# A change to a kernel

A Trainium2 kernel in Tile for eight cores. Each change is traced through the code before it is run; then its result is given, and at the end why.

## The inputs

From the reference program:

~~~python
kernel_name = 'mk_recurrent_d2_jaxref_r8_68408b'
~~~

The reference program's inputs, by name, type and shape, before any split over the cores:

~~~text
L0_attn_x: bfloat16 [1, 2048, 128]
L0_attn_kernel: bfloat16 [3, 16, 128, 64]
L0_attn_WO: bfloat16 [1, 1024, 128]
L0_ffn_W1: bfloat16 [512, 128]
L0_ffn_b1: bfloat16 [512]
L0_ffn_W2: bfloat16 [128, 512]
L0_ffn_b2: bfloat16 [128]
L1_attn_qkv_w: bfloat16 [3072, 128]
L1_attn_out_w: bfloat16 [128, 1024]
L1_attn_bias_p: bfloat16 [16, 1, 1]
L1_attn_bias_a: bfloat16 [16, 1, 1]
L1_attn_rope_freqs: bfloat16 [32]
L1_ffn_Wr: bfloat16 [128, 8]
L1_ffn_br: bfloat16 [8]
L1_ffn_ln_g: bfloat16 [128]
L1_ffn_ln_b: bfloat16 [128]
L1_ffn_W1: bfloat16 [8, 128, 512]
L1_ffn_b1: bfloat16 [8, 512]
L1_ffn_W2: bfloat16 [8, 512, 128]
L1_ffn_b2: bfloat16 [8, 128]
~~~

## The kernel

This version passes the check below. Lines that stand in the diff are not repeated here, as marked.

~~~python
import math
import concourse.bass as bass
from concourse import mybir
F32 = mybir.dt.float32
BF = mybir.dt.bfloat16
HF = mybir.dt.float16
I32 = mybir.dt.int32
AF = mybir.ActivationFunctionType
OP = mybir.AluOpType
AX = mybir.AxisListType
EPS = 1e-5
TWO_PI = 2.0 * math.pi
C1 = 6.28125
C2 = TWO_PI - C1
MAGIC = 12582912.0
PI_LO = 3.1415925
NCH = 4
GROUPS = [list(range(8))]
def input_shard_spec():
    cores = ("core_a", "core_b", "hbm")
    return {
        "L0_attn_kernel": (None, cores, None, None),
        "L1_attn_bias_p": (cores, None, None),
        "L1_attn_bias_a": (cores, None, None),
    }
def kernel(tc, ins, outs):
# ... lines 27 to 33 stand in the diff
    es = ExitStack()
    with es:
        sb = es.enter_context(tc.sbuf_pool(name="sb", bufs=1))
        wk = es.enter_context(tc.sbuf_pool(name="wk", bufs=2))
# ... lines 38 to 50 stand in the diff
                out=xt[c][:], in_=x_in[0, c * 512 : (c + 1) * 512, :].rearrange("(p a) d -> p a d", a=4)
            )
            if c == 0:
                w0 = T([128, 3, 2, 64], BF, "w0")
                nc.sync.dma_start(out=w0[:], in_=ins["L0_attn_kernel"][:].rearrange("c h m d -> m c h d"))
                prow = T([1, 4], BF, "prow")
                nc.scalar.dma_start(out=prow[:, 0:2], in_=ins["L1_attn_bias_p"][:].rearrange("h a b -> (a b) h"))
                nc.scalar.dma_start(out=prow[:, 2:4], in_=ins["L1_attn_bias_a"][:].rearrange("h a b -> (a b) h"))
                frow = T([1, 32], BF, "frow")
                nc.scalar.dma_start(out=frow[:], in_=ins["L1_attn_rope_freqs"][:].rearrange("(o f) -> o f", o=1))
        w1n = T([128, 4, 128], BF, "w1n")
        nc.sync.dma_start(out=w1n[:], in_=ins["L0_ffn_W1"][:].rearrange("(ft p) e -> p ft e", p=128))
        w2n = T([128, 512], BF, "w2n")
        nc.sync.dma_start(out=w2n[:], in_=ins["L0_ffn_W2"][:, :])
        fb1 = T([1, 512], BF, "fb1")
# ... lines 66 to 71 stand in the diff
                out=xo[64 * (c % 2) : 64 * (c % 2) + 64, c // 2, :], in_=x_in[0, bass.ds(pid * 64 + c * 512, 64), :]
            )
        qw = T([128, 3, 128], BF, "qw")
        for s in range(3):
            nc.sync.dma_start(out=qw[:, s, :], in_=ins["L1_attn_qkv_w"][bass.ds(pid * 128 + s * 1024, 128), :])
        wo0 = T([128, 8, 128], BF, "wo0")
        wo_v = ins["L0_attn_WO"][0].rearrange("(d r hl) m -> hl d r m", r=8, hl=2)
        for hl in range(2):
            nc.sync.dma_start(out=wo0[hl * 64 : (hl + 1) * 64, :, :], in_=wo_v[hl])
        ow = T([128, 1024], BF, "ow")
        nc.sync.dma_start(out=ow[:], in_=ins["L1_attn_out_w"][:, :])
        wr = T([128, 8], BF, "wr")
        nc.sync.dma_start(out=wr[:], in_=ins["L1_ffn_Wr"][:, :])
        br = T([1, 8], BF, "br")
        nc.sync.dma_start(out=br[:], in_=ins["L1_ffn_br"][:].rearrange("(o f) -> o f", o=1))
        gb = T([1, 256], BF, "gb")
        nc.sync.dma_start(out=gb[:, 0:128], in_=ins["L1_ffn_ln_g"][:].rearrange("(o f) -> o f", o=1))
        nc.sync.dma_start(out=gb[:, 128:256], in_=ins["L1_ffn_ln_b"][:].rearrange("(o f) -> o f", o=1))
        mw1 = T([128, 8, 512], BF, "mw1")
        nc.sync.dma_start(out=mw1[:], in_=ins["L1_ffn_W1"][:].rearrange("e d f -> d e f"))
        mb1 = T([8, 512], BF, "mb1")
        nc.sync.dma_start(out=mb1[:], in_=ins["L1_ffn_b1"][:, :])
        mw2 = T([128, 4, 8, 128], BF, "mw2")
        for ft in range(4):
            nc.sync.dma_start(
                out=mw2[:, ft], in_=ins["L1_ffn_W2"][:, ft * 128 : (ft + 1) * 128, :].rearrange("e p d -> p e d")
            )
# ... lines 99 to 120 stand in the diff
        G.iota(posa_i[:, 0:32], pattern=[[64, 32]], base=0, channel_multiplier=0)
# ... lines 122 to 167 stand in the diff
        V0 = T([128, 16, 2, 65], HF, "V0")
# ... lines 169 to 183 stand in the diff
                V.bn_stats(out=st[:], in_=xt[c][:, a, :])
# ... lines 185 to 213 stand in the diff
            tmp = wk.tile([128, 2], F32, name="tern_tmp")
            V.tensor_copy(out=abh[:, 0:1], in_=ab[:])
            V.tensor_sub(out=tmp[:, 0:1], in0=ab[:], in1=abh[:, 0:1])
# ... lines 217 to 222 stand in the diff
            th = wk.tile([128, 2], F32, name="tern_th")
# ... lines 224 to 264 stand in the diff
                    f = 2 * k + j
# ... lines 266 to 272 stand in the diff
                    PE.matmul(py[:, 0:128], lhsT=hT[:, f, b * 128 : (b + 1) * 128], rhs=w2T[:, f, :], start=(f == 0), stop=False)
# ... lines 274 to 280 stand in the diff
        wrf = T([128, 8], F32, "wrf")
        brf = T([1, 8], F32, "brf")
        gcol = T([128, 2], F32, "gcol")
        iota8 = T([128, 8], F32, "iota8")
        sel = T([8, 8, 128], BF, "sel")
        Cc = T([128, 2048], F32, "Cc")
        Ss = T([128, 2048], F32, "Ss")
        def l1_weights():
            pt = misc(BF)
            for s in range(3):
                PE.transpose(pt[:, s * 128 : (s + 1) * 128], qw[:, s, :], identb[:])
            V.tensor_copy(out=qwT[:], in_=pt[:, 0:384].rearrange("m (s f) -> m s f", s=3))
            v4 = pt[:, 0:256].rearrange("m (s h two d) -> m (s h) two d", s=2, h=2, two=2)
# ... lines 294 to 311 stand in the diff
            for q in range(4):
                V.tensor_scalar(out=ssin[q * 32 : (q + 1) * 32], in0=sc_t[q * 32 : (q + 1) * 32, 0], scalar1=(-1.0, 1.0)[q % 2],
                                scalar2=None, op0=OP.mult)
        def rope_tables(c):
            ca = sc_t[:, 1, 8 * c : 8 * c + 8].unsqueeze(2).to_broadcast([128, 8, 64])
            sa = sc_t[:, 0, 8 * c : 8 * c + 8].unsqueeze(2).to_broadcast([128, 8, 64])
            ssa = ssin[:, 8 * c : 8 * c + 8].unsqueeze(2).to_broadcast([128, 8, 64])
            cb = sc_t[:, 1, 32:96].unsqueeze(1).to_broadcast([128, 8, 64])
            sb_ = sc_t[:, 0, 32:96].unsqueeze(1).to_broadcast([128, 8, 64])
            ssb = ssin[:, 32:96].unsqueeze(1).to_broadcast([128, 8, 64])
            cs = slice(c * 512, (c + 1) * 512)
            t1 = wk.tile([128, 8, 64], F32, name="rt1")
            cv = Cc[:, cs].rearrange("p (a b) -> p a b", a=8)
            sv = Ss[:, cs].rearrange("p (a b) -> p a b", a=8)
            G.tensor_tensor(out=cv, in0=ca, in1=cb, op=OP.mult)
            G.tensor_tensor(out=t1[:], in0=sa, in1=sb_, op=OP.mult)
            G.tensor_tensor(out=cv, in0=cv, in1=t1[:], op=OP.subtract)
            t2 = wk.tile([128, 8, 64], F32, name="rt2")
            G.tensor_tensor(out=sv, in0=ssa, in1=cb, op=OP.mult)
            G.tensor_tensor(out=t2[:], in0=ca, in1=ssb, op=OP.mult)
# ... lines 332 to 351 stand in the diff
            for h in range(2):
                for qt in range(4):
                    PE.matmul(accs[h][:, qt, :], lhsT=e[:, h, qt * 128 : (qt + 1) * 128], rhs=Vm[:, t, h, :],
                              start=(t == 0 and qt == 0), stop=(t == 15 and qt == 3))
        def finish(L, qc):
# ... lines 357 to 372 stand in the diff
        shared = [t[:] for t in orecv[0] + orecv[1] + xg + fin]
        cc = es.enter_context(tc.collective(replica_groups=GROUPS, shared_outs=shared, sems=16))
        sem_i = [0]
        def a2a(dst, src):
            s = cc.sems[sem_i[0]]
            sem_i[0] += 1
            inc = cc.remote_dma_broadcast_einops(dst[:], src[:], remote_sem=s, rearrange="R p S f -> S p R f")
            cc.wait_inc(s, inc, acquire=[dst[:]])
        def ag(dst, src):
            s = cc.sems[sem_i[0]]
            sem_i[0] += 1
            inc = cc.remote_dma_broadcast_einops(dst[:], src, remote_sem=s, repeat="R p f -> S p R f")
            cc.wait_inc(s, inc, acquire=[dst[:]])
        x1 = T([128, 2, 128], F32, "x1")
        xn1 = T([128, 2, 128], F32, "xn1")
        mv1 = T([128, 2, 2], F32, "mv1")
        rs1 = T([128, 2], F32, "rs1")
        xn1T = T([128, 2, 128], F32, "xn1T")
        g1 = T([128, 2, 128], F32, "g1")
# ... lines 392 to 398 stand in the diff
        def combine0(c):
            b, rows = c // 2, slice(64 * (c % 2), 64 * (c % 2) + 64)
            pp = out_proj(0, c)
            t = wk.tile([128, 128], F32, name="cmb")
            V.tensor_mul(out=t[rows], in0=pp, in1=g0[rows, b, :])
            V.tensor_add(out=x1[rows, b, :], in0=t[rows], in1=xo[rows, b, :])
            st = wk.tile([128, 6], F32, name="st1")
            V.bn_stats(out=st[rows], in_=x1[rows, b, :])
            V.bn_aggr(out=mv1[rows, b, :], in_=st[rows])
# ... lines 408 to 448 stand in the diff
            PE.matmul(pl[:, 0:8], lhsT=onesf[:], rhs=brf[:], start=False, stop=True)
            lg = wk.tile([128, 8], F32, name="lg")
            V.tensor_copy(out=lg[:], in_=pl[:, 0:8])
# ... lines 452 to 470 stand in the diff
            V.tensor_copy(out=ohT[:], in_=po[0:8, 0:128])
            v2 = wk.tile([128, 2], F32, name="v2")
            V.tensor_mul(out=v2[:, 0:1], in0=rs1[:, b : b + 1], in1=rs1[:, b : b + 1])
# ... lines 474 to 485 stand in the diff
                for j in range(4):
# ... lines 487 to 500 stand in the diff
                for f in range(4):
                    PE.matmul(py[:], lhsT=hr[:, f, :], rhs=mw2[:, f, 4 * k : 4 * k + 4, :], start=(f == 0), stop=(f == 3))
                for j in range(4):
                    e = 4 * k + j
                    if e == 0:
                        V.tensor_scalar(out=ya[:], in0=py[:, 0:128], scalar1=oh[:, 0:1], scalar2=None, op0=OP.mult)
# ... lines 507 to 516 stand in the diff
            pp = out_proj(1, c)
            t = wk.tile([128, 128], F32, name="cmb")
            V.tensor_mul(out=t[rows], in0=pp, in1=g1[rows, b, :])
            xf = wk.tile([64, 128], BF, name="xf")
# ... lines 521 to 562 stand in the diff
~~~

## The check

Each version is built for the chip and then run in the instruction-level simulator with its race detector on. The run must end, and the outputs must be finite and agree with the reference within bounds. A version can fail by a data race, a semaphore race, a deadlock, NaN or inf, wrong values, a read of memory that it has not written, or a refusal by the build. The simulator fills memory that was never written with NaN and refuses most reads of bytes that still belong to an earlier tile. Tile gives a tile its slot at its first write; tiles of one tag take their slots in the order in which the code first writes them, while other ready work may be reordered; a deadlock over slots is found when the kernel is built.

## Change 1, to the kernel above

~~~diff
--- before.py
+++ after.py
@@ -27,7 +27,6 @@
     nc = tc.nc
     out = outs[0]
     x_in = ins["L0_attn_x"]
-    pid = nc.sync.partition_id()
     V, A, G, PE = nc.vector, nc.scalar, nc.gpsimd, nc.tensor
     fdram = nc.dram_tensor("bias_rows", [2, 4096], BF)
     from contextlib import ExitStack
@@ -38,13 +37,14 @@
         ep = es.enter_context(tc.sbuf_pool(name="ep", bufs=4))
         ps_s = es.enter_context(tc.tile_pool(name="ps_s", bufs=2, space=bass.MemoryType.PSUM))
         ps_a = es.enter_context(tc.tile_pool(name="ps_a", bufs=1, space=bass.MemoryType.PSUM))
-        ps_m = es.enter_context(tc.tile_pool(name="ps_m", bufs=2, space=bass.MemoryType.PSUM))
+        ps_m = es.enter_context(tc.tile_pool(name="ps_m", bufs=1, space=bass.MemoryType.PSUM))
+        es.enter_context(tc.manual_schedule())
         def T(shape, dt, name):
             return sb.tile(shape, dt, name=name)
-        def misc(dt=F32):
+        def misc(dt=F32, track="b"):
             if dt != F32:
-                return ps_m.tile([128, 1024], dt, name="misc_b", tag="misc")
-            return ps_m.tile([128, 512], F32, name="misc", tag="misc")
+                return ps_m.tile([128, 1024], dt, name="misc_h" + track, tag="misc" + track)
+            return ps_m.tile([128, 512], F32, name="misc" + track, tag="misc" + track)
         xt = [T([128, 4, 128], BF, f"xt{c}") for c in range(NCH)]
         for c in range(NCH):
             nc.sync.dma_start(
@@ -66,6 +66,7 @@
         nc.sync.dma_start(out=fb1[:], in_=ins["L0_ffn_b1"][:].rearrange("(o f) -> o f", o=1))
         fb2 = T([1, 128], BF, "fb2")
         nc.sync.dma_start(out=fb2[:], in_=ins["L0_ffn_b2"][:].rearrange("(o f) -> o f", o=1))
+        pid = nc.sync.partition_id()
         xo = T([128, 2, 128], BF, "xo")
         for c in range(NCH):
             nc.sync.dma_start(
@@ -99,22 +100,21 @@
         mb2 = T([8, 128], BF, "mb2")
         nc.sync.dma_start(out=mb2[:], in_=ins["L1_ffn_b2"][:, :])
         identb = T([128, 128], BF, "identb")
+        identh = T([128, 128], HF, "identh")
+        identf = T([128, 128], F32, "identf")
+        half = T([128, 16], F32, "half")
+        onesb = T([1, 256], BF, "onesb")
+        onesh = T([1, 256], HF, "onesh")
+        onesf = T([1, 128], F32, "onesf")
+        allone = T([128, 128], BF, "allone")
         V.memset(identb[:], 0.0)
+        V.memset(onesb[:], 1.0)
+        V.memset(half[:], -0.5)
+        V.memset(onesh[:], 1.0)
+        V.memset(onesf[:], 1.0)
+        V.memset(allone[:], 1.0)
         G.affine_select(out=identb[:], in_=identb[:], pattern=[[-1, 128]], base=0, channel_multiplier=1,
                         compare_op=OP.not_equal, fill=1.0)
-        identh = T([128, 128], HF, "identh")
-        V.tensor_copy(out=identh[:], in_=identb[:])
-        half = T([128, 16], F32, "half")
-        V.memset(half[:], -0.5)
-        onesb = T([1, 256], BF, "onesb")
-        V.memset(onesb[:], 1.0)
-        onesh = T([1, 256], HF, "onesh")
-        V.memset(onesh[:], 1.0)
-        onesf = T([1, 128], F32, "onesf")
-        V.memset(onesf[:], 1.0)
-        identf = T([128, 128], F32, "identf")
-        allone = T([128, 128], BF, "allone")
-        V.memset(allone[:], 1.0)
         dist_i = T([128, 32], I32, "dist_i")
         G.iota(dist_i[:], pattern=[[1, 32]], base=-2047, channel_multiplier=32)
         posa_i = T([128, 96], I32, "posa_i")
@@ -122,46 +122,46 @@
         G.iota(posa_i[:, 32:96], pattern=[[1, 64]], base=0, channel_multiplier=0)
         iota8_i = T([128, 8], I32, "iota8_i")
         G.iota(iota8_i[:], pattern=[[1, 8]], base=0, channel_multiplier=0)
-        pm = misc()
-        PE.matmul(pm[:, 0:4], lhsT=onesb[:, 0:128], rhs=prow[:], start=True, stop=True)
-        frow4 = T([1, 4, 32], BF, "frow4")
-        V.tensor_copy(out=frow4[:], in_=frow[:].unsqueeze(1).to_broadcast([1, 4, 32]))
-        PE.matmul(pm[:, 4:5], lhsT=frow4[:].rearrange("o a f -> o (a f)"), rhs=onesb[:, 0:1], start=True, stop=True)
-        pab = T([128, 8], F32, "pab")
-        V.tensor_copy(out=pab[:, 0:5], in_=pm[:, 0:5])
-        V.tensor_scalar(out=pab[:, 0:2], in0=pab[:, 0:2], scalar1=0.01, scalar2=-1.0, op0=OP.max, op1=OP.mult)
-        V.tensor_scalar(out=pab[:, 2:4], in0=pab[:, 2:4], scalar1=0.01, scalar2=None, op0=OP.max)
+        V.tensor_copy(out=identh[:], in_=identb[:])
         dist = T([128, 32], F32, "dist")
         dist_f = T([128, 32], F32, "dist_f")
         V.tensor_copy(out=dist_f[:], in_=dist_i[:])
         V.scalar_tensor_tensor(out=dist[:], in0=dist_f[:], scalar=-1.0, in1=dist_f[:], op0=OP.mult, op1=OP.max)
+        frow4 = T([1, 4, 32], BF, "frow4")
+        V.tensor_copy(out=frow4[:], in_=frow[:].unsqueeze(1).to_broadcast([1, 4, 32]))
+        pm = misc()
+        PE.matmul(pm[:, 0:4], lhsT=onesb[:, 0:128], rhs=prow[:], start=True, stop=True)
+        PE.matmul(pm[:, 4:5], lhsT=frow4[:].rearrange("o a f -> o (a f)"), rhs=onesb[:, 0:1], start=True, stop=True)
+        pab = T([128, 8], F32, "pab")
+        V.tensor_copy(out=pab[:, 4:5], in_=pm[:, 4:5])
+        V.tensor_scalar(out=pab[:, 0:4], in0=pm[:, 0:4], scalar1=0.01, scalar2=None, op0=OP.max)
         kb = T([128, 2, 32], F32, "kb")
         frw = T([128, 2, 32], BF, "frw")
         for h in range(2):
             A.activation(kb[:, h, :], dist[:], AF.Ln, scale=pab[:, 2 + h : 3 + h], bias=1.0)
+        V.tensor_scalar(out=pab[:, 0:2], in0=pab[:, 0:2], scalar1=-1.0, scalar2=None, op0=OP.mult)
         ang = T([128, 96], F32, "ang")
-        V.tensor_copy(out=ang[:], in_=posa_i[:])
-        V.tensor_scalar(out=ang[:], in0=ang[:], scalar1=pab[:, 4:5], scalar2=None, op0=OP.mult)
         rk = T([128, 2, 96], F32, "rk")
         rr = T([128, 2, 96], F32, "rr")
         sc_t = T([128, 2, 96], F32, "sc_t")
-        for k in range(2):
-            V.tensor_scalar(out=rk[:, k], in0=ang[:], scalar1=1.0 / TWO_PI, scalar2=0.25 * k, op0=OP.mult, op1=OP.add)
-        V.tensor_scalar(out=rk[:], in0=rk[:], scalar1=MAGIC, scalar2=None, op0=OP.add)
-        V.tensor_scalar(out=rk[:], in0=rk[:], scalar1=MAGIC, scalar2=None, op0=OP.subtract)
-        angb = ang[:].unsqueeze(1).to_broadcast([128, 2, 96])
-        V.scalar_tensor_tensor(out=rr[:], in0=rk[:], scalar=-C1, in1=angb, op0=OP.mult, op1=OP.add)
-        V.scalar_tensor_tensor(out=rr[:], in0=rk[:], scalar=-C2, in1=rr[:], op0=OP.mult, op1=OP.add)
-        V.tensor_scalar(out=rr[:, 1], in0=rr[:, 1], scalar1=math.pi / 2, scalar2=None, op0=OP.add)
-        V.tensor_scalar(out=rr[:], in0=rr[:], scalar1=PI_LO, scalar2=-PI_LO, op0=OP.min, op1=OP.max)
-        A.activation(sc_t[:], rr[:], AF.Sin)
-        for h in range(2):
-            A.activation(frw[:, h, :], kb[:, h, :], AF.Exp, scale=pab[:, h : h + 1])
-            nc.sync.dma_start(out=fdram[h].rearrange("(p j) -> p j", j=32), in_=frw[:, h, :])
+        def angles():
+            W = G
+            W.tensor_scalar(out=ang[:], in0=posa_i[:], scalar1=pab[:, 4:5], scalar2=None, op0=OP.mult)
+            for k in range(2):
+                W.tensor_scalar(out=rk[:, k], in0=ang[:], scalar1=1.0 / TWO_PI, scalar2=0.25 * k, op0=OP.mult, op1=OP.add)
+            W.tensor_scalar(out=rk[:], in0=rk[:], scalar1=MAGIC, scalar2=None, op0=OP.add)
+            W.tensor_scalar(out=rk[:], in0=rk[:], scalar1=MAGIC, scalar2=None, op0=OP.subtract)
+            angb = ang[:].unsqueeze(1).to_broadcast([128, 2, 96])
+            for cst in (C1, C2):
+                W.tensor_scalar(out=rr[:], in0=rk[:], scalar1=cst, scalar2=None, op0=OP.mult)
+                W.tensor_tensor(out=rk2[:], in0=(angb if cst == C1 else rk2[:]), in1=rr[:], op=OP.subtract)
+            W.tensor_scalar(out=rk2[:, 1], in0=rk2[:, 1], scalar1=math.pi / 2, scalar2=None, op0=OP.add)
+            W.tensor_scalar(out=rr[:], in0=rk2[:], scalar1=PI_LO, scalar2=-PI_LO, op0=OP.min, op1=OP.max)
+            A.activation(sc_t[:], rr[:], AF.Sin)
+            for h in range(2):
+                A.activation(frw[:, h, :], kb[:, h, :], AF.Exp, scale=pab[:, h : h + 1])
+        rk2 = T([128, 2, 96], F32, "rk2")
         TB = T([128, 2, 3968], BF, "TB")
-        for h in range(2):
-            nc.sync.dma_start(out=TB[:, h, :], in_=bass.AP(fdram, h * 4096, [[1, 128], [1, 3968]]))
-        V.tensor_copy(out=identf[:], in_=identb[:])
         xnT = T([128, 2048], HF, "xnT")
         Q0 = T([128, 2048], HF, "Q0")
         K0 = T([128, 2048], HF, "K0")
@@ -169,15 +169,13 @@
         Q1 = T([128, 2048], BF, "Q1")
         K1 = T([128, 2048], BF, "K1")
         V1 = T([128, 16, 2, 65], BF, "V1")
-        G.memset(V0[:, :, :, 64:65], 1.0)
-        G.memset(V1[:, :, :, 64:65], 1.0)
         def rstd_of(var, n, tag):
             ve = wk.tile([128, n], F32, name="ve_" + tag)
             V.tensor_scalar(out=ve[:], in0=var, scalar1=EPS, scalar2=None, op0=OP.add)
             rs = wk.tile([128, n], F32, name="rs_" + tag)
             G.tensor_tensor(out=rs[:], in0=ve[:], in1=half[:, 0:n], op=OP.pow)
             return rs
-        def l0_chunk(c):
+        def l0_norm(c):
             mv = wk.tile([128, 4, 2], F32, name="mv0")
             for a in range(4):
                 st = wk.tile([128, 6], F32, name="st0", bufs=4)
@@ -185,29 +183,32 @@
                 V.bn_aggr(out=mv[:, a, :], in_=st[:])
             rs = rstd_of(mv[:, :, 1], 4, "l0")
             xn = wk.tile([128, 4, 128], HF, name="xn0")
+            W = V if c == 0 else G
             for a in range(4):
-                V.tensor_scalar(out=xn[:, a, :], in0=xt[c][:, a, :], scalar1=mv[:, a, 0:1], scalar2=rs[:, a : a + 1],
+                W.tensor_scalar(out=xn[:, a, :], in0=xt[c][:, a, :], scalar1=mv[:, a, 0:1], scalar2=rs[:, a : a + 1],
                                 op0=OP.subtract, op1=OP.mult)
-            pt = misc(HF)
+            return xn
+        def l0_t(c, xn):
+            cs = slice(c * 512, (c + 1) * 512)
+            pt = misc(HF, "a")
             for a in range(4):
                 PE.transpose(pt[:, a * 128 : (a + 1) * 128], xn[:, a, :], identh[:])
-            cs = slice(c * 512, (c + 1) * 512)
             ev = A.copy if c == 0 else V.tensor_copy
             ev(out=xnT[:, cs].rearrange("d (p a) -> d p a", a=4),
                in_=pt[:, 0:512].rearrange("d (a p) -> d p a", a=4))
-            pq = misc()
-            PE.matmul(pq[:], lhsT=w0[:, 0], rhs=xnT[:, cs], start=True, stop=True)
-            pk = misc()
-            PE.matmul(pk[:], lhsT=w0[:, 1], rhs=xnT[:, cs], start=True, stop=True)
-            V.tensor_copy(out=Q0[:, cs], in_=pq[:])
-            ev(out=K0[:, cs], in_=pk[:])
-            pv = misc()
+        def l0_proj(c, which, track, ev):
+            cs = slice(c * 512, (c + 1) * 512)
+            p = misc(F32, track)
+            PE.matmul(p[:], lhsT=w0[:, which], rhs=xnT[:, cs], start=True, stop=True)
+            ev(out=(Q0, K0)[which][:, cs], in_=p[:])
+        def l0_v(c, track):
+            pv = misc(F32, track)
             for a in range(4):
                 PE.matmul(pv[:, a * 128 : (a + 1) * 128], lhsT=xnT[:, c * 512 + a * 128 : c * 512 + (a + 1) * 128],
                           rhs=w0[:, 2], start=True, stop=True)
             V.tensor_copy(out=V0[:, 4 * c : 4 * c + 4, :, 0:64],
                           in_=pv[:].rearrange("t (a h d) -> t a h d", a=4, h=2))
-        def ternary(src, n_elem, name):
+        def ternary(src, n_elem, wT):
             ab = wk.tile([128, 1], F32, name="tern_ab")
             V.tensor_reduce(out=ab[:], in_=src, axis=AX.X, op=OP.add, apply_absolute_value=True)
             abh = wk.tile([128, 3], BF, name="tern_abh")
@@ -217,6 +218,7 @@
             V.tensor_copy(out=abh[:, 1:2], in_=tmp[:, 0:1])
             V.tensor_sub(out=tmp[:, 1:2], in0=tmp[:, 0:1], in1=abh[:, 1:2])
             V.tensor_copy(out=abh[:, 2:3], in_=tmp[:, 1:2])
+            yield
             pt = misc()
             for k in range(3):
                 PE.matmul(pt[:, 0:1], lhsT=allone[:], rhs=abh[:, k : k + 1], start=(k == 0), stop=(k == 2))
@@ -224,41 +226,47 @@
             V.tensor_scalar(out=th[:, 0:1], in0=pt[:, 0:1], scalar1=1.0 / n_elem, scalar2=1e-8, op0=OP.mult, op1=OP.max)
             V.tensor_scalar(out=th[:, 1:2], in0=th[:, 0:1], scalar1=-0.5, scalar2=None, op0=OP.mult)
             V.tensor_scalar(out=th[:, 0:1], in0=th[:, 0:1], scalar1=0.5, scalar2=None, op0=OP.mult)
+            yield
             neg = wk.tile([128, 512], BF, name="tern_neg")
             pos = wk.tile([128, 512], BF, name="tern_pos")
             V.tensor_scalar(out=neg[:], in0=src, scalar1=th[:, 1:2], scalar2=None, op0=OP.is_lt)
             V.tensor_scalar(out=pos[:], in0=src, scalar1=th[:, 0:1], scalar2=None, op0=OP.is_gt)
             V.tensor_sub(out=pos[:], in0=pos[:], in1=neg[:])
+            yield
             pw = misc(BF)
             for k in range(4):
                 PE.transpose(pw[:, k * 128 : (k + 1) * 128], pos[:, k * 128 : (k + 1) * 128], identb[:])
-            wT = T([128, 4, 128], BF, name)
             V.tensor_copy(out=wT[:], in_=pw[:, 0:512].rearrange("e (k f) -> e k f", k=4))
-            return wT
+            yield
         g0 = T([128, 2, 128], F32, "g0")
         def silu_into(dst, z):
             th = wk.tile([128, 128], F32, name="silu_t")
             A.activation(th[:], z, AF.Tanh, scale=0.5)
             V.tensor_scalar(out=th[:], in0=th[:], scalar1=0.5, scalar2=0.5, op0=OP.mult, op1=OP.add)
             V.tensor_mul(out=dst, in0=th[:], in1=z)
+        w1T = T([128, 4, 128], BF, "w1T")
+        w2T = T([128, 4, 128], BF, "w2T")
         def ffn0():
-            w1T = ternary(w1n[:].rearrange("p f e -> p (f e)"), 65536.0, "w1T")
-            w2T = ternary(w2n[:], 65536.0, "w2T")
             mv = wk.tile([128, 2, 2], F32, name="mvo")
             for b in range(2):
                 st = wk.tile([128, 6], F32, name="sto")
                 V.bn_stats(out=st[:], in_=xo[:, b, :])
                 V.bn_aggr(out=mv[:, b, :], in_=st[:])
             rs = rstd_of(mv[:, :, 1], 2, "own")
+            yield
             xno = wk.tile([128, 2, 128], HF, name="xno")
-            pt = misc(HF)
             for b in range(2):
                 V.tensor_scalar(out=xno[:, b, :], in0=xo[:, b, :], scalar1=mv[:, b, 0:1], scalar2=rs[:, b : b + 1],
                                 op0=OP.subtract, op1=OP.mult)
+            yield
+            pt = misc(HF)
+            for b in range(2):
                 PE.transpose(pt[:, b * 128 : (b + 1) * 128], xno[:, b, :], identh[:])
             xoT = T([128, 256], HF, "xoT")
             V.tensor_copy(out=xoT[:], in_=pt[:, 0:256])
-            hT = T([128, 4, 256], HF, "hT")
+            yield
+            yield from ternary(w1n[:].rearrange("p f e -> p (f e)"), 65536.0, w1T)
+            hp = T([128, 4, 256], F32, "hp")
             for k in range(2):
                 ph = misc()
                 for j in range(2):
@@ -266,7 +274,13 @@
                     PE.matmul(ph[:, j * 256 : (j + 1) * 256], lhsT=w1T[:, f, :], rhs=xoT[:], start=True, stop=False)
                     PE.matmul(ph[:, j * 256 : (j + 1) * 256], lhsT=fb1[:, f * 128 : (f + 1) * 128], rhs=onesh[:],
                               start=False, stop=True)
-                A.activation(hT[:, 2 * k : 2 * k + 2, :], ph[:].rearrange("p (j t) -> p j t", j=2), AF.Gelu)
+                V.tensor_copy(out=hp[:, 2 * k : 2 * k + 2, :], in_=ph[:].rearrange("p (j t) -> p j t", j=2))
+                yield
+            yield
+            hT = T([128, 4, 256], HF, "hT")
+            A.activation(hT[:], hp[:], AF.Gelu)
+            yield
+            yield from ternary(w2n[:], 65536.0, w2T)
             for b in range(2):
                 py = misc()
                 for f in range(4):
@@ -274,7 +288,9 @@
                 PE.matmul(py[:, 0:128], lhsT=onesh[:, 0:128], rhs=fb2[:], start=False, stop=True)
                 z = wk.tile([128, 128], F32, name="z0")
                 V.tensor_copy(out=z[:], in_=py[:, 0:128])
+                yield
                 silu_into(g0[:, b, :], z[:])
+                yield
         qwT = T([128, 3, 128], BF, "qwT")
         qwTs = T([128, 2, 128], BF, "qwTs")
         owT = T([128, 8, 128], BF, "owT")
@@ -294,18 +310,22 @@
             o4 = qwTs[:].rearrange("m s (h two d) -> m (s h) two d", h=2, two=2)
             V.tensor_copy(out=o4[:, :, 0, :], in_=v4[:, :, 1, :])
             V.tensor_copy(out=o4[:, :, 1, :], in_=v4[:, :, 0, :])
+            yield
             for k in range(2):
                 pt = misc(BF)
                 for j in range(4):
                     PE.transpose(pt[:, j * 128 : (j + 1) * 128], ow[:, (4 * k + j) * 128 : (4 * k + j + 1) * 128], identb[:])
                 V.tensor_copy(out=owT[:, 4 * k : 4 * k + 4, :], in_=pt[:, 0:512].rearrange("f (j m) -> f j m", j=4))
+                yield
             V.tensor_copy(out=wrf[:], in_=wr[:])
             V.tensor_copy(out=brf[:], in_=br[:])
             pg = misc()
             for k in range(2):
                 PE.matmul(pg[:, k : k + 1], lhsT=gb[:, k * 128 : (k + 1) * 128], rhs=onesb[:, 0:1], start=True, stop=True)
             V.tensor_copy(out=gcol[:], in_=pg[:, 0:2])
+            yield
             V.tensor_copy(out=iota8[:], in_=iota8_i[:])
+            V.tensor_copy(out=identf[:], in_=identb[:])
             V.tensor_copy(out=sel[:], in_=identb[0:8, 0:8].unsqueeze(2).to_broadcast([8, 8, 128]))
         ssin = T([128, 96], F32, "ssin")
         def rope_prep():
@@ -332,20 +352,31 @@
             G.tensor_tensor(out=sv, in0=sv, in1=t2[:], op=OP.add)
         accs = [None, None]
         Rall = T([128, 8, 2, 4], F32, "Rall")
-        def unit(L, qc, t):
-            Qm, Km, Vm = (Q0, K0, V0) if L == 0 else (Q1, K1, V1)
+        def score(u):
+            L, qc, t = u
+            Qm, Km = (Q0, K0) if L == 0 else (Q1, K1)
             s = ps_s.tile([128, 2, 512], F32, name="score")
             for h in range(2):
                 hp = slice(h * 64, (h + 1) * 64)
                 PE.matmul(s[:, h, :], lhsT=Km[hp, t * 128 : (t + 1) * 128], rhs=Qm[hp, qc * 512 : (qc + 1) * 512],
                           start=True, stop=True)
-            e = ep.tile([128, 2, 512], HF if L == 0 else BF, name=f"e{L}", tag="e", bufs=6)
+            return s
+        def expo(u, s):
+            L = u[0]
+            e = ep.tile([128, 2, 512], HF if L == 0 else BF, name=f"e{L}", tag="e", bufs=5)
             A.activation(e[:], s[:], AF.Exp, scale=(1.0 / 65536.0 if L == 0 else 0.125))
-            if L == 1:
-                e2 = ep.tile([128, 2, 512], BF, name="em", bufs=6)
-                x0 = qc * 512 - t * 128 + 1920
-                V.tensor_tensor(out=e2[:], in0=e[:], in1=TB[:, :, x0 : x0 + 512], op=OP.mult)
-                e = e2
+            return e
+        def biased(u, e):
+            L, qc, t = u
+            if L == 0:
+                return e
+            e2 = ep.tile([128, 2, 512], BF, name="em", bufs=5)
+            x0 = qc * 512 - t * 128 + 1920
+            V.tensor_tensor(out=e2[:], in0=e[:], in1=TB[:, :, x0 : x0 + 512], op=OP.mult)
+            return e2
+        def av(u, e):
+            L, qc, t = u
+            Vm = V0 if L == 0 else V1
             if t == 0:
                 accs[0] = ps_a.tile([128, 4, 65], F32, name="acc0")
                 accs[1] = ps_a.tile([128, 4, 65], F32, name="acc1")
@@ -357,16 +388,18 @@
             dt, ident = (HF, identh) if L == 0 else (BF, identb)
             on = wk.tile([128, 4, 128], dt, name=f"on{L}")
             for h in range(2):
+                V.reciprocal(out=Rall[:, 4 * L + qc, h, :], in_=accs[h][:, :, 64])
+            for h in range(2):
                 R = Rall[:, 4 * L + qc, h, :]
-                V.reciprocal(out=R, in_=accs[h][:, :, 64])
                 V.tensor_tensor(out=on[:, :, h * 64 : (h + 1) * 64], in0=accs[h][:, :, 0:64],
                                 in1=R.unsqueeze(2).to_broadcast([128, 4, 64]), op=OP.mult)
-            pt = misc(dt)
+            yield
+            pt = misc(dt, "a")
             for qt in range(4):
                 PE.transpose(pt[:, qt * 128 : (qt + 1) * 128], on[:, qt, :], ident[:])
             os_ = wk.tile([128, 8, 64], dt, name=f"osend{L}")
             V.tensor_copy(out=os_[:], in_=pt[:, 0:512].rearrange("f (r i) -> f r i", r=8))
-            return os_
+            a2a(orecv[L][qc], os_)
         orecv = [[T([128, 8, 64], HF if L == 0 else BF, f"or{L}{c}") for c in range(NCH)] for L in range(2)]
         xg = [T([128, 8, 64], BF, f"xg{c}") for c in range(NCH)]
         fin = [T([64, 8, 128], BF, f"fin{c}") for c in range(NCH)]
@@ -392,7 +425,7 @@
         def out_proj(L, c):
             o = 64 * (c % 2)
             w = wo0 if L == 0 else owT
-            pp = misc()
+            pp = misc(F32, "a")
             for r in range(8):
                 PE.matmul(pp[o : o + 64, 0:128], lhsT=orecv[L][c][:, r, :], rhs=w[:, r, :], start=(r == 0), stop=(r == 7))
             return pp[o : o + 64, 0:128]
@@ -408,41 +441,46 @@
             ve = wk.tile([128, 1], F32, name="ve1")
             V.tensor_scalar(out=ve[rows], in0=mv1[rows, b, 1:2], scalar1=EPS, scalar2=None, op0=OP.add)
             G.tensor_tensor(out=rs1[rows, b : b + 1], in0=ve[rows], in1=half[rows, 0:1], op=OP.pow)
+            yield
             V.tensor_scalar(out=xn1[rows, b, :], in0=x1[rows, b, :], scalar1=mv1[rows, b, 0:1],
                             scalar2=rs1[rows, b : b + 1], op0=OP.subtract, op1=OP.mult)
-            pt = misc()
+            yield
+            pt = misc(F32, "a")
             PE.transpose(pt[:, 0:64], xn1[rows, b, :], identf[rows, rows])
             xs = wk.tile([128, 64], BF, name="xs")
             V.tensor_copy(out=xs[:], in_=pt[:, 0:64])
             ag(xg[c], xs[:])
             V.tensor_copy(out=xn1T[:, b, rows], in_=pt[:, 0:64])
+            yield
         def l1_proj(c):
             cs = slice(c * 512, (c + 1) * 512)
             xr = xg[c][:].rearrange("d r i -> d (r i)")
             xv = wk.tile([128, 4, 128], BF, name="xv")
             G.tensor_copy(out=xv[:], in_=xr.rearrange("d (a p) -> d a p", p=128)[:, :, ::-1])
-            for s, dst in ((1, K1), (0, Q1)):
-                p1 = misc()
+            def qk(s, dst):
+                p1 = misc(F32, "a")
                 PE.matmul(p1[:], lhsT=qwT[:, s, :], rhs=xr, start=True, stop=True)
                 m1 = wk.tile([128, 512], BF, name="m1")
                 V.tensor_tensor(out=m1[:], in0=p1[:], in1=Cc[:, cs], op=OP.mult)
-                p2 = misc()
+                yield
+                p2 = misc(F32, "a")
                 PE.matmul(p2[:], lhsT=qwTs[:, s, :], rhs=xr, start=True, stop=True)
                 m2 = wk.tile([128, 512], BF, name="m2")
                 V.tensor_tensor(out=m2[:], in0=p2[:], in1=Ss[:, cs], op=OP.mult)
-                dv = dst[:, cs]
-                if s == 1:
-                    dv = dv.rearrange("f (a p) -> f a p", p=128)[:, :, ::-1]
-                    V.tensor_tensor(out=dv, in0=m1[:].rearrange("f (a p) -> f a p", p=128),
-                                    in1=m2[:].rearrange("f (a p) -> f a p", p=128), op=OP.add)
-                else:
-                    V.tensor_tensor(out=dv, in0=m1[:], in1=m2[:], op=OP.add)
-            pv = misc()
+                dv = dst[:, cs].rearrange("f (a p) -> f a p", p=128)
+                V.tensor_tensor(out=(dv[:, :, ::-1] if s == 1 else dv), in0=m1[:].rearrange("f (a p) -> f a p", p=128),
+                                in1=m2[:].rearrange("f (a p) -> f a p", p=128), op=OP.add)
+                yield
+            yield from qk(1, K1)
+            pv = misc(F32, "a")
             for a in range(4):
-                PE.matmul(pv[:, a * 128 : (a + 1) * 128], lhsT=xv[:, a, :], rhs=qwT[:, 2, :],
-                          start=True, stop=True)
+                PE.matmul(pv[:, a * 128 : (a + 1) * 128], lhsT=xv[:, a, :], rhs=qwT[:, 2, :], start=True, stop=True)
             V.tensor_copy(out=V1[:, 4 * c : 4 * c + 4, :, 0:64],
                           in_=pv[:].rearrange("t (a h d) -> t a h d", a=4, h=2))
+            yield
+            flags.add(("kv", 1, c))
+            yield from qk(0, Q1)
+            flags.add(("q", 1, c))
         def moe(b):
             pl = misc()
             PE.matmul(pl[:, 0:8], lhsT=xn1T[:, b, :], rhs=wrf[:], start=True, stop=False)
@@ -452,19 +490,24 @@
             mx = wk.tile([128, 4], F32, name="mx")
             V.reduce_max(out=mx[:, 0:1], in_=lg[:], axis=AX.X)
             V.tensor_scalar(out=mx[:, 1:2], in0=mx[:, 0:1], scalar1=-1.0, scalar2=None, op0=OP.mult)
+            yield
             ex = wk.tile([128, 8], F32, name="ex")
             A.activation(ex[:], lg[:], AF.Exp, bias=mx[:, 1:2])
+            yield
             V.reduce_sum(out=mx[:, 2:3], in_=ex[:], axis=AX.X)
             gate = wk.tile([128, 1], F32, name="gate")
             V.reciprocal(out=gate[:], in_=mx[:, 2:3])
+            yield
             eq = wk.tile([128, 8], F32, name="eq")
             V.tensor_scalar(out=eq[:], in0=lg[:], scalar1=mx[:, 0:1], scalar2=None, op0=OP.is_equal)
             V.scalar_tensor_tensor(out=eq[:], in0=eq[:], scalar=-8.0, in1=iota8[:], op0=OP.mult, op1=OP.add)
             V.tensor_reduce(out=mx[:, 3:4], in_=eq[:], axis=AX.X, op=OP.min)
             oh = wk.tile([128, 8], F32, name="oh")
             V.tensor_scalar(out=oh[:], in0=eq[:], scalar1=mx[:, 3:4], scalar2=None, op0=OP.is_equal)
+            yield
             ohb = wk.tile([128, 8], BF, name="ohb")
             V.tensor_copy(out=ohb[:], in_=oh[:])
+            yield
             po = misc(BF)
             PE.transpose(po[0:8, 0:128], ohb[:], identb[:])
             ohT = wk.tile([8, 128], BF, name="ohT")
@@ -474,12 +517,15 @@
             V.tensor_mul(out=v2[:, 0:1], in0=v2[:, 0:1], in1=mv1[:, b, 1:2])
             V.tensor_scalar(out=v2[:, 0:1], in0=v2[:, 0:1], scalar1=EPS, scalar2=None, op0=OP.add)
             G.tensor_tensor(out=v2[:, 1:2], in0=v2[:, 0:1], in1=half[:, 0:1], op=OP.pow)
+            yield
             xb = wk.tile([128, 128], BF, name="xb")
             V.tensor_scalar(out=xb[:], in0=xn1[:, b, :], scalar1=v2[:, 1:2], scalar2=None, op0=OP.mult)
+            yield
             pt = misc(BF)
             PE.transpose(pt[:, 0:128], xb[:], identb[:])
             xl = wk.tile([128, 128], BF, name="xl")
             V.tensor_scalar(out=xl[:], in0=pt[:, 0:128], scalar1=gcol[:, 0:1], scalar2=gcol[:, 1:2], op0=OP.mult, op1=OP.add)
+            yield
             xm = wk.tile([128, 8, 128], BF, name="xm")
             for k in range(2):
                 pb = misc()
@@ -487,14 +533,18 @@
                     PE.matmul(pb[:, j * 128 : (j + 1) * 128], lhsT=sel[:, 4 * k + j, :], rhs=ohT[:], start=True, stop=True)
                 V.tensor_tensor(out=xm[:, 4 * k : 4 * k + 4, :], in0=pb[:].rearrange("p (j t) -> p j t", j=4),
                                 in1=xl[:].unsqueeze(1).to_broadcast([128, 4, 128]), op=OP.mult)
+                yield
+            yield
             ph = misc()
             for f in range(4):
                 fs = slice(f * 128, (f + 1) * 128)
                 for e in range(8):
                     PE.matmul(ph[:, fs], lhsT=mw1[:, e, fs], rhs=xm[:, e, :], start=(e == 0), stop=False)
                 PE.matmul(ph[:, fs], lhsT=mb1[:, fs], rhs=ohT[:], start=False, stop=True)
+                yield
             hr = wk.tile([128, 4, 128], BF, name="hr")
             V.tensor_scalar(out=hr[:], in0=ph[:].rearrange("p (f t) -> p f t", f=4), scalar1=0.0, scalar2=None, op0=OP.max)
+            yield
             ya = wk.tile([128, 128], F32, name="ya")
             for k in range(2):
                 py = misc()
@@ -507,10 +557,15 @@
                     else:
                         V.scalar_tensor_tensor(out=ya[:], in0=py[:, j * 128 : (j + 1) * 128], scalar=oh[:, e : e + 1],
                                                in1=ya[:], op0=OP.mult, op1=OP.add)
+                    if j % 2:
+                        yield
+            yield
             pb2 = misc()
             PE.matmul(pb2[:, 0:128], lhsT=ohT[:], rhs=mb2[:], start=True, stop=True)
             V.tensor_add(out=ya[:], in0=ya[:], in1=pb2[:, 0:128])
+            yield
             V.tensor_scalar(out=ya[:], in0=ya[:], scalar1=gate[:], scalar2=None, op0=OP.mult)
+            yield
             silu_into(g1[:, b, :], ya[:])
         def combine1(c):
             b, rows = c // 2, slice(64 * (c % 2), 64 * (c % 2) + 64)
@@ -521,42 +576,133 @@
             V.tensor_add(out=t[rows], in0=t[rows], in1=x1[rows, b, :])
             V.tensor_copy(out=xf[:], in_=t[rows])
             ag(fin[c], xf[:])
+            yield
             nc.sync.dma_start(out=out[0, c * 512 : (c + 1) * 512, :].rearrange("(r i) d -> i r d", r=8), in_=fin[c][:])
-        for c in range(NCH):
-            l0_chunk(c)
-            for t in range(4 * c, 4 * c + 4):
-                unit(0, 0, t)
-        rope_prep()
-        rope_tables(0)
-        ffn0()
-        l1_weights()
-        for qc in range(1, NCH):
-            rope_tables(qc)
-        a2a(orecv[0][0], finish(0, 0))
-        for qc in range(1, NCH):
-            for t in range(16):
-                unit(0, qc, t)
-                if t == 4:
-                    combine0(qc - 1)
-                if t == 7:
-                    l1_proj(qc - 1)
-                if t == 9 and qc == 2:
-                    moe(0)
-            a2a(orecv[0][qc], finish(0, qc))
-        for t in range(12):
-            unit(1, 0, t)
-            if t == 2:
-                combine0(3)
-            if t == 4:
-                l1_proj(3)
-        for t in range(12, 16):
-            unit(1, 0, t)
-        moe(1)
-        a2a(orecv[1][0], finish(1, 0))
-        for qc in range(1, NCH):
-            for t in range(16):
-                unit(1, qc, t)
-                if t == 6:
-                    combine1(qc - 1)
-            a2a(orecv[1][qc], finish(1, qc))
-        combine1(3)
+        G.memset(V0[:, :, :, 64:65], 1.0)
+        xn_c = l0_norm(0)
+        l0_t(0, xn_c)
+        l0_proj(0, 0, "a", V.tensor_copy)
+        l0_proj(0, 1, "b", A.copy)
+        angles()
+        for h in range(2):
+            nc.sync.dma_start(out=fdram[h].rearrange("(p j) -> p j", j=32), in_=frw[:, h, :])
+        for h in range(2):
+            nc.sync.dma_start(out=TB[:, h, :], in_=bass.AP(fdram, h * 4096, [[1, 128], [1, 3968]]))
+        def load_rest(c):
+            xn = l0_norm(c)
+            yield
+            l0_t(c, xn)
+            yield
+            l0_proj(c, 1, "a", V.tensor_copy)
+            l0_v(c, "b")
+            yield
+        def prologue_rest():
+            for c in range(1, NCH):
+                yield from load_rest(c)
+                flags.add(("kv", 0, c))
+            for c in range(1, NCH):
+                l0_proj(c, 0, "a", V.tensor_copy)
+                flags.add(("q", 0, c))
+                yield
+        def pool_work():
+            G.memset(V1[:, :, :, 64:65], 1.0)
+            rope_prep()
+            for qc in range(NCH):
+                rope_tables(qc)
+                yield
+            flags.add("rope")
+        flags = set()
+        def need(*names):
+            while not flags.issuperset(names):
+                yield
+        def mark(name, gen):
+            yield from gen
+            flags.add(name)
+        def waits(n):
+            for _ in range(n):
+                yield
+        def chain0(c):
+            yield from need(("sent", 0, c))
+            yield from waits(2)
+            yield from need("ffn0", "w1")
+            yield from combine0(c)
+            flags.add(("x1", c))
+            yield from waits(2)
+            yield from need("w1", "rope")
+            yield from l1_proj(c)
+        def chain1(c):
+            yield from need(("sent", 1, c))
+            yield from waits(2)
+            yield from need(("moe", c // 2))
+            yield from combine1(c)
+        def moe_after(b):
+            yield from need(("x1", 2 * b), ("x1", 2 * b + 1))
+            yield from moe(b)
+            flags.add(("moe", b))
+        flags.update({("kv", 0, 0), ("q", 0, 0)})
+        units = [(L, qc, t) for L in range(2) for qc in range(NCH) for t in range(16)]
+        tracks = {"f": [], "a": [], "b": [], "c": []}
+        def pump():
+            for q in tracks.values():
+                while q:
+                    try:
+                        next(q[0])
+                        break
+                    except StopIteration:
+                        q.pop(0)
+        l0_v(0, "a")
+        tracks["a"].append(prologue_rest())
+        tracks["c"].append(pool_work())
+        pend = []
+        hold = 0
+        sc_next = score(units[0])
+        prev = None
+        n = 0
+        while n < len(units) or pend or prev:
+            if n < len(units):
+                s_cur = sc_next
+                if n + 1 < len(units):
+                    L, qc, t = units[n + 1]
+                    k = 0
+                    while not flags.issuperset({("kv", L, t // 4), ("q", L, qc)}):
+                        pump()
+                        k += 1
+                        assert k < 200
+                    if k:
+                        print("late unit", units[n + 1], k)
+                    sc_next = score(units[n + 1])
+                e = expo(units[n], s_cur)
+                cur = (n, units[n], e)
+            else:
+                cur = None
+            if prev:
+                pend.append((prev[0], prev[1], biased(prev[1], prev[2])))
+            prev = cur
+            done = 0
+            while pend and done < 2 and not hold:
+                k, u, e2 = pend[0]
+                if u[0] == 1 and k + 2 > n and n < len(units):
+                    break
+                av(u, e2)
+                pend.pop(0)
+                done += 1
+                if u[2] == 15:
+                    f = finish(u[0], u[1])
+                    next(f)
+                    tracks["f"].append(mark(("sent", u[0], u[1]), f))
+                    tracks["a"].append((chain0 if u[0] == 0 else chain1)(u[1]))
+                    hold = 2
+                    break
+            if hold:
+                hold -= 1
+            if n == 8:
+                tracks["b"].append(mark("ffn0", ffn0()))
+                tracks["b"].append(mark("w1", l1_weights()))
+            if n == 50:
+                tracks["b"].append(moe_after(0))
+            if n == 80:
+                tracks["b"].append(moe_after(1))
+            pump()
+            n += 1
+        while any(tracks.values()):
+            pump()
~~~

### Trace

1. Hunks in order.
- `pid` moves below the `fb2` load.
- `ps_m` goes to bufs=1 with tags `misca`/`miscb`, and `tc.manual_schedule()` is entered.
- Constants are regrouped and the `identf` copy moves into `l1_weights`.
- `pab` is rebuilt. The angle chain moves to GpSimd with new `rk2`, and `frw`/`fdram`/`TB` DMAs move later.
- `l0_chunk` splits into `l0_norm`, `l0_t`, `l0_proj`, `l0_v`.
- `ternary`, `ffn0`, `l1_weights`, `finish`, `combine0`, `l1_proj`, `moe`, `combine1` become generators; `hp` is new.
- `unit` splits into `score`, `expo`, `biased`, `av`; `e` and `em` go from 6 to 5 slots.
- The driver becomes a loop over 128 units with four tracks and `flags`.

2. PSUM space. `score` is 2x512 fp32 = 4 KiB, two banks, bufs=2: 4 banks. `acc0`, `acc1` are 4x65x4 = 1040 B, one bank each: 2. `misca`, `miscb` take 1 each. The total is 8 of 8 banks. The 2-byte form, 1024 x 2 = 2 KiB, also fits one bank.

3. SBUF. `hp` adds 4 KiB and `rk2` 768 B; `e` and `em` each lose one 2 KiB slot. Net growth is 768 B. The large printed tiles are TB 15.5 KiB, Cc and Ss 16, mw1 and mw2 16, the Q/K/V set with `xnT` about 28, buffers for the exchanges about 20, `e`/`em` 20; the kernel before the change fitted, and 768 B more likely fits too.

4. Does `pid` have a reader before its new place? The first printed use is `bass.ds(pid * 64 + c * 512, 64)` for `xo`, just below it; the earlier loads use fixed slices. Closed.

5. Constants. `identb` is memset on Vector, then `G.affine_select`, then `V.tensor_copy(out=identh[:], in_=identb[:])`. `half`, `onesb`, `onesh`, `onesf`, `allone` are written before any use. `identf` is now written near the end of `l1_weights`; its reader is the transpose in `combine0`, reached after `need("ffn0", "w1")`, and "w1" is added by `mark` only when `l1_weights` has ended. Closed.

6. `pab`. Columns 0:4 become max(pm, 0.01). `Ln` takes columns 2 and 3. Then columns 0:2 are multiplied by -1, before `angles()` emits the `Exp` that uses them. The values equal the old ones. The two start=True matmuls share a bank, but the second clears bits, not data, as the Trainium skill states in PSUM — Partial Sum Buffer. Columns 0:4 survive.

7. Angles. `rk2` is created after the `def` but before `angles()` is called. First trip: rr = rk*C1, rk2 = ang - rr. Second: rr = rk*C2, rk2 = rk2 - rr. Then pi/2 is added to row 1 and the clamp goes to `rr`. This is the old arithmetic. MAGIC is added and subtracted by separate instructions, so fp32 rounding happens between them. Are the operands legal on GpSimd? `posa_i`, `pab`, `ang`, `rk`, `rr`, `rk2` are all SBUF. The int32 input has an fp32 output, so it is not the native integer add; the Trainium skill describes the ordinary elementwise path as fp32. Positions are below 2048. Closed.

8. `l0_norm` uses GpSimd for c > 0. It reads `xt`, `mv`, `rs`, all SBUF, and writes fp16 `xn`. No PSUM operand. Closed.

9. Can a single misc slot be held while another tile of its tag is wanted by earlier code? Tag a: `finish`, `out_proj`, `combine0`, `qk` and `pv` each emit their last PSUM read before the next `yield`. Tag b: `moe` holds `ph` over four yields and `py` over several. Another user of b is `l0_v(c, "b")` in `prologue_rest`. Chunks 1 to 3 take three yields each, finishing by about pump 10; the first moe is queued at n=50. The early b tiles in `ffn0` are read before they yield. No crossing.

10. Unit loop, first trips. Before n=0, `score(units[0])` uses Q0 and K0 chunk 0, both projected. At n=0 it emits score 1, then expo 0. At n=1 score 2 wants the slot of score 0, whose `expo` is already emitted. At n=1 unit 0 enters `pend` and `av` runs; `l0_v(0, "a")` and the V0 ones column precede it. At n=3 unit 4 needs ("kv",0,1): pumps at n=0,1,2 did the three parts, and one extra pump sets the flag. It needs k=1, below 200.

11. Chunk end. `av(15)` runs at n=16, then `next(f)` emits all accumulator reads before the next `acc0` allocation. hold becomes 2, drops to 1, blocks n=17, and at n=18 units 16 and 17 run. Live `e` tiles peak at about 3 of 5. In L1, with the two-unit lag, the finish at n=k+2 leaves em for k+1, k+2, k+3 live two iterations later: 3 of 5. Closed.

12. Layer change. `av(63)` runs at n=64. The f track goes first in `pump`, so ("sent",0,3) is set there. `chain0(3)` waits at 64 and 65, `combine0` yields at 66, 67, 68, waits at 69 and 70, then `l1_proj` yields at 71, 72, 73; at 74 ("kv",1,3) is set. Unit 76 is scored at n=75. It is ready, and extra pumps would cover a slip.

13. Can `need` wait for ever? Track a runs chain0(0..3), then chain1(0..3). chain0 needs "ffn0", "w1" from b and "rope" from c, never moe. moe(0) needs x1 of 0 and 1; moe(1) needs 2 and 3. chain1 needs moe. The order has no cycle. At the end `prev` becomes None, the lag test drops since `n < len(units)` is false, and the last loop drains the tracks, including `chain1(3)` and its output DMA.

14. Exchanges. Four a2a for L0, four ag to `xg`, four a2a for L1, four ag to `fin`: 16 calls for `sems=16`, each semaphore used once. The Python order is the same on all cores, and every send precedes its own wait, so a wait needs only sends that no later wait blocks. Destinations are distinct. Closed.

15. Work tiles with 2 slots held across yields: `mx`, `oh`, `xl`, `xm`, `ya` belong to moe, whose two runs are sequential on b. `xv` has one per `l1_proj`, also sequential. `silu_t` is used only on b. `on` is finished in the same pump. No third tile is first written while one of two still has a later reader.

16. DRAM bounce. Both `fdram` writes precede both `TB` reads on sync. The Trainium skill, DMA: Bandwidth & Descriptors, warns that one queue does not order dependent DMAs, so a completion wait is needed. The pair still names the same `fdram` tensor, so tracked dependencies supply it; only its place in the code moved. The largest read index, 127+3967 = 4094, lies inside 4096.

17. What `manual_schedule` does internally is not printed; the emission order itself is a valid order, with every reader after its writer. The riskiest new access is the L1 score read of K1 chunk 3, closed by `flags.add(("kv", 1, c))` standing after the K1 and V1 writes. The remaining doubt is the builder's acceptance of the GpSimd forms. No fault was found, so a pass is forecast.

Verdict before the run: it passes the check (chance of passing: 84 in 100).

### Result

The version passed the check.

## Why change 1 passed

A near version read memory that it had not written, or went out of bounds:

~~~text
concourse.bass_interp.WorkerFailure: Worker process crashed during simulation: 1 (exit code 1), 2 (exit code 1), 3 (exit code 1), 6 (exit code 1), 7 (exit code 1), 8 (exit code 1)
Worker 1 raised RuntimeError: Attempt to read data for sbuf tensor g0_226 (id: 58) accessed memory that's uninitialized
(The other workers' errors are in this exception's `raised`, and on stderr.)
~~~

From that version to this one (the hunks that bear on the fault; 3 others are left out):

~~~diff
--- before.py
+++ after.py
@@ -607,19 +611,36 @@
                 rope_tables(qc)
                 yield
+            flags.add("rope")
+        flags = set()
+        def need(*names):
+            while not flags.issuperset(names):
+                yield
+        def mark(name, gen):
+            yield from gen
+            flags.add(name)
         def waits(n):
             for _ in range(n):
                 yield
         def chain0(c):
-            yield from finish(0, c)
-            yield from waits(3)
+            yield from need(("sent", 0, c))
+            yield from waits(2)
+            yield from need("ffn0", "w1")
             yield from combine0(c)
+            flags.add(("x1", c))
             yield from waits(2)
+            yield from need("w1", "rope")
             yield from l1_proj(c)
         def chain1(c):
-            yield from finish(1, c)
-            yield from waits(3)
+            yield from need(("sent", 1, c))
+            yield from waits(2)
+            yield from need(("moe", c // 2))
             yield from combine1(c)
+        def moe_after(b):
+            yield from need(("x1", 2 * b), ("x1", 2 * b + 1))
+            yield from moe(b)
+            flags.add(("moe", b))
+        flags.update({("kv", 0, 0), ("q", 0, 0)})
         units = [(L, qc, t) for L in range(2) for qc in range(NCH) for t in range(16)]
-        tracks = {"a": [], "b": [], "c": []}
+        tracks = {"f": [], "a": [], "b": [], "c": []}
         def pump():
             for q in tracks.values():
@@ -659,4 +688,7 @@
                 done += 1
                 if u[2] == 15:
+                    f = finish(u[0], u[1])
+                    next(f)
+                    tracks["f"].append(mark(("sent", u[0], u[1]), f))
                     tracks["a"].append((chain0 if u[0] == 0 else chain1)(u[1]))
                     hold = 2
@@ -664,11 +696,11 @@
             if hold:
                 hold -= 1
-            if n == 16:
-                tracks["b"].append(ffn0())
-                tracks["b"].append(l1_weights())
+            if n == 8:
+                tracks["b"].append(mark("ffn0", ffn0()))
+                tracks["b"].append(mark("w1", l1_weights()))
             if n == 50:
-                tracks["b"].append(moe(0))
+                tracks["b"].append(moe_after(0))
             if n == 80:
-                tracks["b"].append(moe(1))
+                tracks["b"].append(moe_after(1))
             pump()
             n += 1
~~~

The easiest place to break was the read of `g0` in `combine0`, `V.tensor_mul(out=t[rows], in0=pp, in1=g0[rows, b, :])`. Tile tracks dependencies in the order in which the generators emit, and `g0` is written only at the end of `ffn0`, by `silu_into(g0[:, b, :], z[:])` on track b, while `combine0` runs on track a. Nothing but a flag joins the tracks.

The passing version has `yield from need("ffn0", "w1")` ahead of `yield from combine0(c)`, and `mark("ffn0", ffn0())` adds the flag only after `ffn0` has ended. So the write always comes first in program order, and Tile sees an ordinary read after write. `w1` covers `identf` likewise.

The near version had only `yield from waits(3)` there, and queued `ffn0()` at `n == 16`, where `finish(0, 0)` and chain0 start. `ffn0` as printed yields 16 times before its first `silu_into`; chain0 reached `combine0` after about five pumps. The read was emitted before any write, and the message names exactly that: `g0_226` "accessed memory that's uninitialized". A later write cannot order an earlier read. The rule comes from the code and the message: dependencies follow emission order, so a read emitted first has no writer to wait for.

The trace in hindsight. The forecast was right. Step 13 decided the absence of deadlock; the `g0` guard itself was never spelled out. Step 5 used the same line, `need("ffn0", "w1")`, only for `identf`, and step 17 named K1 as the riskiest read, though the near version failed on `g0`.

Step 12 is false in its timing. "w1" is added on track b in the pump of n=31, so `chain0(0)` enters `combine0` only at n=32 and ends at n=42. Each later chain0 takes 12 pumps, so `chain0(3)` starts at n=66, not 64. ("kv",1,3) is not yet set when unit 76 is to be scored at n=75, and two extra pumps set it; the step's last clause, that extra pumps cover a slip, holds.

Step 9 is false in one detail: `moe` holds each `py` over one yield before its last read, not over several. Its conclusion that nothing crosses stands.

Step 3 rested on estimates. The pass settles the doubt in step 17 over builder acceptance and GpSimd forms for the simulator; the chip is not run.

To carry over. When a kernel under manual scheduling is split into interleaved generators, check for each read across tracks that a flag set after the writer's last emission gates it; a fixed number of yields is no such gate.
